# A change to a kernel

A Trainium2 kernel in raw Bass. Each change is traced through the code before it is run; then its result is given, and at the end why.

## The inputs

The reference program's inputs, by name, type and shape:

~~~text
x: float32 [2, 1024, 2048]
ctx_4096: float32 [2, 2048, 2048]
g_xattn: float32 [1]
g_ffn: float32 [1]
L0_xattn_x1_scale: float32 [1]
L0_xattn_x1_zp: float32 [1]
L0_xattn_x2_scale: float32 [1]
L0_xattn_x2_zp: float32 [1]
L0_ffn_U: float32 [2048, 512]
L0_ffn_S: float32 [512]
L0_ffn_V: float32 [2048, 512]
~~~

## The kernel

This version passes the check below. Parts that the changes do not touch are left out, as marked.

~~~python
import concourse.bass as bass
from concourse import mybir
from contextlib import ExitStack
def gated_block_program(nc, x, ctx_in, params, U_t, S, V, out):
    f32, bf16, f16 = mybir.dt.float32, mybir.dt.bfloat16, mybir.dt.float16
    i32, u8 = mybir.dt.int32, mybir.dt.uint8
    ALU, ACT, AX = mybir.AluOpType, mybir.ActivationFunctionType, mybir.AxisListType
    P = 128
    NB, SEQ, D = x.shape
    RANK = V.shape[1]
    KT = D // P
    RT = RANK // P
    W = 512
    HW = 1024
    NQ = D // W
    TB = SEQ // P
    NT = NB * TB
    CK = 2
    CQ = KT // CK
    CB = NQ * CQ
    KS = CQ - 1
    R = 4
    G = 3
# ... lines 24 to 37 left out
    es = ExitStack()
    with es:
        def sb(name, shape, dt):
# ... lines 41 to 62 stand in the diff
        st1 = sb("st1", [P, NQ, 6], f32)
        st2 = sb("st2", [P, R, NQ, 6], f32)
        ln1 = sb("ln1", [P, 2, 10], f32)
        ln2 = sb("ln2", [P, 2, 10], f32)
        r1p = sb("r1p", [P, R, NQ], f32)
        bvec = sb("bvec", [P, R, 2], f32)
        ssq = sb("ssq", [P, 8 + 2 * NQ], f32)
# ... lines 70 to 72 left out
        bank = [es.enter_context(nc.psum_tensor(f"bank{i}", [P, W], f32)) for i in range(8)]
        hs, hT = hbuf[:, 0, :, :], hbuf[:, 1, :, :]
        x_u8 = qn[:, HW:D].bitcast(u8)
        s_all = corr[:, 3 * W:3 * W + RANK]
        v_raw = u_hl[:, :, :, :, :].rearrange("p n r a w -> p (n r) (a w)").bitcast(f32)
        junk = hT.rearrange("p k w -> p (k w)").bitcast(bf16)
        flat2 = lambda a: a.rearrange("p a w -> p (a w)")
        v_room = v_hl[:, :, :, :].rearrange("p k a w -> p k (a w)").bitcast(f32)
# ... lines 81 to 91 stand in the diff
                   (flat2(stage[:, 0, :, :]), flat2(stage[:, 1, :, :])),
                   (flat2(u8r[:, 0:4, :]).bitcast(f32), flat2(u8r[:, 4:8, :]).bitcast(f32))]
        u_half = lambda n, i: u_homes[n][i]
        u_raw = lambda n, r: u_homes[n][r // 2][:, r % 2 * W:(r % 2 + 1) * W]
        (C_R1, C_R2, C_C1, C_C2, C_NC1, C_NC2, _, C_F2, C_TG1, C_TG2, C_AF1, C_AF2, C_A, C_AFF,
# ... lines 97 to 101 left out
        x_in = [[sem(f"x_in{i}_{n}") for n in range(NQ)] for i in range(R)]
# ... lines 103 to 105 left out
        spare_in = {k: sem(f"spare_in_{k}") for k in ("xn", "qn", "corr0", "corr1")}
        v_in = [sem(f"v_in{i}") for i in range(CQ)]
        u_in = [sem(f"u_in{n}") for n in range(NQ)]
        qT_in = sem("qT_in")
        xT_in = [sem(f"xT_in{g}") for g in range(2)]
        hT_in = sem("hT_in")
        hT_written = sem("hT_written")
# ... lines 113 to 119 stand in the diff
        tanh_ready = sem("tanh_ready")
        small = sem("small")
        ratio_ready = sem("ratio_ready")
# ... lines 123 to 126 left out
        ctx_u8_dve = sem("ctx_u8_dve")
        ctx_u8_pool = sem("ctx_u8_pool")
        q2_pool = sem("q2_pool")
# ... lines 130 to 135 stand in the diff
        root1_ready = sem("root1_ready")
        var2_ready = sem("var2_ready")
# ... lines 138 to 142 left out
        t_written = sem("t_written")
        t_read = sem("t_read")
        x1_row = sem("x1_row")
        x1_pre = sem("x1_pre")
        s1_done = sem("s1_done")
        x1_ready = sem("x1_ready")
        st2_ready = sem("st2_ready")
        xn_ready = sem("xn_ready")
        xs_hi = sem("xs_hi")
        xs_lo = sem("xs_lo")
        mm3_half = sem("mm3_half")
# ... lines 154 to 166 left out
        xq = lambda t, n: ring[:, t % R, n * W:(n + 1) * W]
        MIXED = [(6, 0), (6, 1), (7, 0), (6, 2), (6, 3), (7, 1), (7, 2), (7, 3)]
        unit = lambda t, n: G * n + t if t < G else 6 * NQ + MIXED.index((t, n)) if t in (6, 7) else NQ * t + n
# ... lines 170 to 172 left out
        on_dve = lambda c: c in WHOLE or CQ <= c < CB and c % 2 == 1
        act_u8 = lambda c: c + 1 - sum(i <= c for i in WHOLE + POOL_WHOLE)
        dve_count = lambda c: sum(on_dve(i) for i in range(c + 1))
        pool_count = lambda c: c + 1 - dve_count(c)
        unit_bank = lambda t, n: bank[4 * (n % 2) + t] if t < G else bank[(unit(t, n) - NQ * G) % 3]
        colsum_bank = lambda b, n: bank[4 * (n % 2) + 3] if b == 0 else bank[(0, 1, 3, 4)[n]]
        h_bank = lambda u: bank[3 + u % 2]
# ... lines 180 to 186 stand in the diff
        q2_chunk = lambda c: flat2(q2[:, c % CB // CQ, CK * (c % CQ):CK * (c % CQ) + CK, :])
        KORD = [[12, 13, 14, 15, 8, 9, 10, 11], [0, 1, 2, 3, 4, 5, 6, 7]]
        VORD = [k // 2 for g in KORD for k in g[::2]]
        VP = KT // 2
# ... lines 191 to 196 stand in the diff
        for c in range(CB):
            SPOT[c] = (stages[c % NST], stage_in[c % NST], c - NST)
        pair = lambda a: a.rearrange("p (a w) -> p a w", a=CK)
        PLACES = {"stage0": (stage0, stage_in[8]), "stage1": (stage1, stage_in[9]),
                  "xn": (pair(xn[:, :]), spare_in["xn"]), "qn": (pair(qn[:, :].bitcast(f32)), spare_in["qn"]),
                  "corr0": (pair(corr[:, 0:HW]), spare_in["corr0"]), "corr1": (pair(corr[:, HW:D]), spare_in["corr1"])}
# ... lines 203 to 216 left out
        def _(pool):
            def op2(c):
# ... lines 219 to 228 left out
                if b > 0:
                    pool.wait_ge(s1_done, unit(TB * b - 1, n) + 1)
                nc.gpsimd.tensor_scalar(q2_chunk(c), u8r[:, c % NU8, :], C_NC2, 1.0, ALU.add, ALU.mult)\
                    .then_inc(q2_pool, 1)
            def pre_row(t):
                pool.wait_ge(q_u8, part_count(t))
                pool.wait_ge(row_ready, t + 1)
                nc.gpsimd.tensor_scalar(xt(t), xt(t), bvec[:, t % R, 1:2], 1.0, ALU.add, ALU.mult).then_inc(x1_row, 1)
            def pre(t, n):
# ... lines 238 to 251 stand in the diff
            for n in range(NQ - 1):
                for i, c in enumerate(range(CQ * (n + 1), CQ * (n + 2), 2)):
                    op2(c)
                    if n == 0 and i < G:
                        pre_row(i)
                for t in range(G):
                    pre(t, n)
            for t in range(G):
                pre(t, NQ - 1)
            for t in range(G, NT):
# ... lines 262 to 273 stand in the diff
                        pre(t, n)
                elif t == 6:
# ... lines 276 to 280 left out
        def _(sp):
            def load_x(t, n):
                if t >= R:
                    sp.wait_ge(y_stored[t % R][n], 16 * (t // R))
                sp.dma_start(xq(t, n), x_rows[t * P:(t + 1) * P, n * W:(n + 1) * W]).then_inc(x_in[t % R][n], 16)
            def load_chunk(c):
                b, n, i = chunk(c)
                if c >= NST and c - NST in WHOLE:
                    sp.wait_ge(ctx_u8_dve, WHOLE.index(c - NST) + 1)
                elif c >= NST and c - NST in POOL_WHOLE:
                    sp.wait_ge(ctx_u8_pool, POOL_WHOLE.index(c - NST) + 1)
                elif c >= NST:
                    sp.wait_ge(ctx_u8, act_u8(c - NST))
                sp.dma_start(SPOT[c][0], ctx_k[b, :, CK * i:CK * i + CK, n * W:(n + 1) * W]).then_inc(SPOT[c][1], 16)
            def load_v(j):
# ... lines 296 to 302 stand in the diff
                sp.dma_start_transpose(qT_of(t), qn[:, :]).then_inc(qT_in, 16)
            def x_transpose_half(u, g):
                sp.wait_ge(xs_hi, 2 * u + g + 1)
                sp.wait_ge(xs_lo, 2 * u + g + 1)
                if u >= 1:
                    sp.wait_ge(mm3_half, 2 * (u - 1) + g + 1)
                else:
                    sp.wait_ge(s1_done, S1_END(G - 1))
                sp.dma_start_transpose(xT[:, g, :, :, :].rearrange("p a k w -> p (a k) w"),
                                       flat2(xs[:, g, :, :])).then_inc(xT_in[g], 16)
            def x_transpose(u):
                x_transpose_half(u, 0)
                x_transpose_half(u, 1)
            def h_transpose(u):
                sp.wait_ge(h_hi, u + 1)
# ... lines 318 to 325 stand in the diff
            def store(u, n):
                if NQ * u + n == NQ * NT - 1:
                    for h in range(2):
                        o = n * W + h * W // 2
                        sp.wait_ge(y_ready, NQ * NT + h)
                        sp.dma_start(out_rows[u * P:(u + 1) * P, o:o + W // 2], ring[:, u % R, o:o + W // 2])\
                            .then_inc(y_stored[u % R][n], 16)
                    return
                sp.wait_ge(y_ready, NQ * u + n + 1)
                sp.dma_start(out_rows[u * P:(u + 1) * P, n * W:(n + 1) * W], xq(u, n)).then_inc(y_stored[u % R][n], 16)
            def turn(u, h=True, x=None, x_last=None):
# ... lines 337 to 422 left out
            for n in range(NQ):
                store(4, n)
            for n in range(NQ):
                load_x(8, n)
            h_transpose(6)
            turn(5, False)
            q_transpose(8)
            h_transpose(7)
# ... lines 431 to 448 stand in the diff
        @block.tensor
        def _(pe):
            def q_pieces(t, h):
# ... lines 452 to 461 stand in the diff
                    pe.wait_ge(q2_dve, dve_count(c))
                else:
                    pe.wait_ge(q2_pool, pool_count(c))
            def colsum(n, k0=0, k1=KT):
                if k0 == 0 and n >= 2:
                    pe.wait_ge(corr_ready, n - 1)
# ... lines 468 to 479 stand in the diff
                else:
                    pe.wait_ge(h_hi, TB - 1 + n - 2)
                    pe.wait_ge(h_lo, TB - 1 + n - 2)
                for a in range(CK):
                    mm = nc.tensor.matmul(colsum_bank(1, n)[:, :], ones_h[:, :], k_sums(n)[:, a * W:(a + 1) * W],
                                          start=(a == 0), stop=(a == CK - 1))
                mm.then_inc(colsum_done, 1)
            def s1_part(t, n, k0=0, k1=KT):
                i = unit(t, n)
                if k0 == 0:
                    if t < G:
                        if n == 0:
                            pe.wait_ge(t_read, 2 * t + 1)
                        if n >= 2:
                            pe.wait_ge(x1_ready, unit(t, n - 2) + 1)
                    else:
                        if n == 0:
                            pe.wait_ge(qT_in, 16 * (t - G + 1))
                        if i < NQ * G + 3:
                            pe.wait_ge(x1_ready, unit(i - NQ * G, 2) + 1)
                        else:
                            pe.wait_ge(x1_ready, i - 2)
                        if t == TB and n == 0:
                            pe.wait_ge(corr_ready, 2 * NQ - 1)
                for k in range(k0, k1):
                    if t < G and n == 0 and k == KT // 2:
                        pe.wait_ge(t_read, 2 * t + 2)
                    mm = nc.tensor.matmul(unit_bank(t, n)[:, :], qT_of(t)[:, k, :], q2[:, n, k, :],
                                          start=(k == 0), stop=(k == KT - 1))
                if k1 == KT:
                    mm.then_inc(s1_done, 1)
# ... lines 511 to 516 stand in the diff
                elif u == 1:
                    pe.wait_ge(x1_ready, unit(0, NQ - 1) + 1)
                    pe.wait_ge(norm_ready, 1)
# ... lines 520 to 526 left out
                for g in range(2):
# ... lines 528 to 537 left out
                    for a, k in enumerate(KORD[g]):
                        if u == 0 and a % 2 == 0:
                            pe.wait_ge(split_lo, VORD.index(k // 2) + 1)
                        mm = nc.tensor.matmul(h_bank(u)[:, :], xT[:, g, 0, k % 8, :], v_hl[:, k, 1, :],
                                              start=False, stop=(g == 1 and a == 7))
                    mm.then_inc(mm3_half, 1)
            def x_pieces(g):
                pe.wait_ge(xs_hi, 2 * X_PE + g + 1)
                pe.wait_ge(xs_lo, 2 * X_PE + g + 1)
                for half in range(2):
                    if 2 * g + half < 3:
                        pe.wait_ge(x1_ready, S1_END(TB - 1) - (2, 1, 0)[2 * g + half])
                    else:
# ... lines 551 to 566 stand in the diff
                    pe.wait_ge(hT_copied, H_PE.index(u) + 1)
                else:
                    pe.wait_ge(hT_in, 16 * h_dma(u))
                for n in range(NQ):
                    i = NQ * u + n
                    if i < 2:
                        pe.wait_ge(x1_ready, unit(1 + i, NQ - 1) + 1)
# ... lines 574 to 578 left out
                    if u == 0:
                        pe.wait_ge(split_hi, VP + RT * (n + 1))
                    t_hi, t_lo = hT_of(u)[:, 0:RT, :], hT_of(u)[:, RT:2 * RT, :]
                    if i == NQ * NT - 1:
                        for h in range(2):
# ... lines 584 to 586 left out
                            dst, w = y_bank(i + h)[:, o:o + W // 2], u_hl[:, n, :, :, o:o + W // 2]
# ... lines 588 to 590 left out
                            for r in range(RT):
                                mm = nc.tensor.matmul(dst, t_hi[:, r, :], w[:, r, 1, :], start=False, stop=(r == RT - 1))
# ... lines 593 to 597 left out
                    for r in range(RT):
                        if u == 0:
                            pe.wait_ge(split_lo, VP + RT * n + r + 1)
                        mm = nc.tensor.matmul(y_bank(i)[:, :], t_hi[:, r, :], u_hl[:, n, r, 1, :],
                                              start=False, stop=(r == RT - 1))
                    mm.then_inc(y_done, 1)
            def norm_sums(g):
                c0, c1 = 8 * g, 8 * g + 8
                pe.wait_ge(sq_done, c1)
                if g == 0:
                    pe.wait_ge(corr_ready, NQ - 1)
                    dst = bank[3][:, c0:c1]
                else:
                    pe.wait_ge(corr_ready, NQ)
                    dst = bank[7][:, c0:c1]
# ... lines 613 to 673 left out
            mm4(7)
            s1_part(8, 0)
            colsum_of_sums(3)
            for n in range(1, NQ):
# ... lines 678 to 689 stand in the diff
            def op1(c):
                act.wait_ge(SPOT[c][1], LANDED[c])
                if c >= NU8 and c < CB or c >= CB + NU8:
                    if on_dve(c - NU8):
                        act.wait_ge(q2_dve, dve_count(c - NU8))
                    else:
                        act.wait_ge(q2_pool, pool_count(c - NU8))
# ... lines 697 to 708 left out
            def op2(t):
                if t < G:
                    for h in range(2):
                        act.wait_ge(q_u8, part_count(t, h))
                        if h == 1:
                            act.wait_ge(qn_ready, part_count(t, 0))
                        nc.scalar.activation(qn[:, h * HW:(h + 1) * HW], x_u8[:, h * HW:(h + 1) * HW], ACT.Identity,
                                             bias=C_NC1, accum_out=r1p[:, t % R, h:h + 1]).then_inc(qn_ready, 1)
                else:
                    act.wait_ge(q_u8, part_count(t))
                    if t >= R:
                        act.wait_ge(row_ready, t - R + 1)
                    nc.scalar.activation(qn[:, :], x_u8, ACT.Identity, bias=C_NC1,
                                         accum_out=r1p[:, t % R, 0:1]).then_inc(qn_ready, 1)
# ... lines 723 to 729 stand in the diff
            def root2(u):
                act.wait_ge(var2_ready, u + 1)
                nc.scalar.activation(ln2[:, u % 2, 3:4], ln2[:, u % 2, 1:2], ACT.Sqrt, bias=C_EPS).then_inc(root2_ready, 1)
            def weight_root(g):
                w0, w1 = GROUPS[g]
                act.wait_ge(norm_total, g + 1)
                nc.scalar.activation(wsc[:, 1, w0:w1], wsc[:, 0, w0:w1], ACT.Sqrt).then_inc(norm_root, 1)
# ... lines 737 to 742 stand in the diff
                    act.wait_ge(xT_in[g], 16 * x_dma(u - 1))
                nc.scalar.activation(xs[:, g, 0, :], xhalf(u, g), ACT.Identity, bias=bias, scale=scale).then_inc(xs_hi, 1)
            def x_hi(u):
                x_hi_half(u, 0)
                x_hi_half(u, 1)
            def hid_hi(u):
                act.wait_ge(mm3_half, 2 * u + 2)
                if u - 1 in H_PE:
                    act.wait_ge(hT_written, H_PE.index(u - 1) + 1)
                elif u > 0:
                    act.wait_ge(hT_in, 16 * h_dma(u - 1))
                else:
                    act.wait_ge(s1_done, S1_END(G - 1))
                nc.scalar.activation(hs[:, 0:RT, :].rearrange("p k w -> p (k w)"), h_bank(u)[:, :], ACT.Copy, scale=HS)\
                    .then_inc(h_hi, 1)
# ... lines 758 to 921 left out
            hid_hi(7)
            stream(30, 32)
            root1(9)
            for n in range(NQ - 1):
                column_correction(1, n)
            op2(9)
# ... lines 928 to 946 stand in the diff
            smalls = [0]
            def step(ins):
# ... lines 949 to 976 left out
            def sums1(t):
                for n in range(NQ):
                    dve.wait_ge(x_in[t % R][n], 16 * (t // R + 1))
                    ins = nc.vector.bn_stats(st1[:, n, :], xq(t, n))
                ins.then_inc(st_done, 1)
            def variance1(t):
                mean, var, neg, _, half_var = [ln1[:, t % 2, i:i + 1] for i in range(5)]
                dve.wait_ge(st_done, t + 1)
                nc.vector.bn_aggr(ln1[:, t % 2, 0:2], st1[:, :, :]).then_inc(var1_ready, 1)
                dve.wait_ge(var1_ready, t + 1)
                early(ts(neg, mean, -1.0, None, ALU.mult))
                early(ts(half_var, var, EPS, -0.5, ALU.add, ALU.mult))
            def quantise(t):
# ... lines 990 to 995 left out
                step(ts(bias, neg, scale, P_Z1, ALU.mult, ALU.add))
                if 0 < t <= G:
                    dve.wait_ge(t_written, 2 * t)
                elif t > G:
                    dve.wait_ge(qT_in, 16 * (t - G))
                if t == R:
# ... lines 1002 to 1007 stand in the diff
                           ALU.mult, ALU.add).then_inc(q_u8, 1)
                else:
                    ts(x_u8, xt(t), scale, bias, ALU.mult, ALU.add).then_inc(q_u8, 1)
            def row_correction(t):
                dve.wait_ge(qn_ready, part_count(t))
                if t >= R:
                    dve.wait_ge(x1_row, t - R + 1)
                if t < G:
                    ins = ts(bvec[:, t % R, 1:2], r1p[:, t % R, 0:1], r1p[:, t % R, 1:2], C_AF2, ALU.add, ALU.mult)
                else:
                    ins = ts(bvec[:, t % R, 1:2], r1p[:, t % R, 0:1], C_AF2, None, ALU.mult)
                ins.then_inc(row_ready, 1)
            def op2(c):
                if c in WHOLE:
                    dve.wait_ge(SPOT[c][1], LANDED[c])
                    if c >= NU8:
                        dve.wait_ge(q2_dve, dve_count(c - NU8))
                    ts(u8r[:, c % NU8, :], flat2(SPOT[c][0]), C_R2, P_Z2, ALU.mult, ALU.add).then_inc(ctx_u8_dve, 1)
                    dve.wait_ge(ctx_u8_dve, WHOLE.index(c) + 1)
                else:
                    dve.wait_ge(ctx_u8, act_u8(c))
                ts(q2_chunk(c), u8r[:, c % NU8, :], C_NC2, None, ALU.add).then_inc(q2_dve, 1)
            def x1_unit(t, n):
                i = unit(t, n)
                dve.wait_ge(x1_pre, i + 1)
                dve.wait_ge(s1_done, i + 1)
                stt(xq(t, n), unit_bank(t, n)[:, :], C_A, xq(t, n), ALU.mult, ALU.add).then_inc(x1_ready, 1)
                dve.wait_ge(x1_ready, i + 1)
                nc.vector.bn_stats(st2[:, t % R, n, :], xq(t, n)).then_inc(st2_ready, 1)
# ... lines 1037 to 1045 stand in the diff
                dve.wait_ge(var2_ready, u + 1)
                early(ts(neg, mean, -1.0, None, ALU.mult))
                early(ts(half_var, var, EPS, -0.5, ALU.add, ALU.mult))
            def scale2(u):
# ... lines 1050 to 1055 left out
                ts(bias, neg, scale, None, ALU.mult).then_inc(ln2_ready, 1)
            def stats2(u):
                variance2(u)
                scale2(u)
            def x_lo_half(u, g):
                mean, scale = ln2[:, u % 2, 0:1], ln2[:, u % 2, 8:9]
                if 2 * u + g > 0:
                    dve.wait_ge(xs_lo, 2 * u + g)
                if u == TB and g == 0:
                    dve.wait_ge(colsum_done, 2 * NQ)
                if u == 6 and g == 0:
                    dve.wait_ge(ctx_u8, act_u8(XN_CHUNK))
                ts(xn[:, :], xhalf(u, g), mean, scale, ALU.subtract, ALU.mult).then_inc(xn_ready, 1)
                dve.wait_ge(xn_ready, 2 * u + g + 1)
                dve.wait_ge(xs_hi, 2 * u + g + 1)
                tt(xs[:, g, 1, :], xn[:, :], xs[:, g, 0, :], ALU.subtract).then_inc(xs_lo, 1)
            def x_lo(u):
                x_lo_half(u, 0)
                x_lo_half(u, 1)
# ... lines 1075 to 1080 left out
            def hid_lo(u):
                dve.wait_ge(h_hi, u + 1)
                flat = lambda a: a.rearrange("p k w -> p (k w)")
                stt(flat(hs[:, RT:2 * RT, :]), h_bank(u)[:, :], HS, flat(hs[:, 0:RT, :]), ALU.mult, ALU.subtract)\
                    .then_inc(h_lo, 1)
# ... lines 1086 to 1098 left out
            def y_unit(u, n):
                i = NQ * u + n
                if i == NQ * NT - 1:
                    for h in range(2):
                        o = h * W // 2
                        dve.wait_ge(y_done, i + 1 + h)
                        stt(xq(u, n)[:, o:o + W // 2], y_bank(i + h)[:, o:o + W // 2], cy[:, n:n + 1],
                            xq(u, n)[:, o:o + W // 2], ALU.mult, ALU.add).then_inc(y_ready, 1)
                    return
                dve.wait_ge(y_done, i + 1)
                stt(xq(u, n), y_bank(i)[:, :], cy[:, n:n + 1], xq(u, n), ALU.mult, ALU.add).then_inc(y_ready, 1)
            def y_units(u):
                for n in range(NQ):
                    y_unit(u, n)
# ... lines 1113 to 1301 left out
            y_unit(7, 2)
            row_correction(9)
            y_unit(7, 3)
            sums1(10)
            variance1(10)
# ... lines 1307 to 1340 stand in the diff
    import numpy as _np
    import concourse.bacc as _bacc
# ... lines 1343 to 1346 left out
    S = _np.asarray(inputs['L0_ffn_S'])
# ... lines 1348 to 1361 left out
~~~

## The check

Each version is built for the chip and then run in the instruction-level simulator with its race detector on. The run must end, and the outputs must be finite and agree with the reference within bounds. A version can fail by a data race, a semaphore race, a deadlock, NaN or inf, wrong values, a read of memory that it has not written, or a refusal by the build. The simulator fills memory that was never written with NaN and refuses most reads of bytes that still belong to an earlier tile. The race detector takes semaphore waits and drains, with what follows from them, as order. Queue order serves between TensorE's matmuls and transposes, except in the row-tile case below; on another engine it does not order a compute instruction's write after an earlier compute instruction's read, whatever the distance. It also counts as data races, when nothing orders them, two engines on one PSUM bank and 32-partition quadrant, reads included; two matmuls from different row tiles of one tiling mode into one bank and quadrant; and two Pool instructions in which different Q7 cores both read or both write the same 16 partitions, the cores being counted from each operand's start partition. A wait on an engine's compute instruction covers its earlier compute instructions. Most reads of SBUF or PSUM bytes last written under another tensor's name are refused, padding included.

## Change 1, to the kernel above

~~~diff
--- before.py
+++ after.py
@@ -41,22 +41,21 @@
             return es.enter_context(nc.sbuf_tensor(name, shape, dt))
         def sem(name):
             return es.enter_context(nc.semaphore(name))
-        q2 = sb("q2", [P, NQ, KT, W], bf16)
+        q2 = sb("q2", [P, NQ, KT, W], f16)
         v_hl = sb("v_hl", [P, KT, 2, W], f16)
         u_hl = sb("u_hl", [P, NQ, RT, 2, W], f16)
         ring = sb("ring", [P, R, D], f32)
         corr = sb("corr", [P, D], f32)
-        qn = sb("qn", [P, D], bf16)
-        qT = sb("qT", [P, 2, KT, P], bf16)
+        qn = sb("qn", [P, D], f16)
+        qT = sb("qT", [P, 2, KT, P], f16)
         xn = sb("xn", [P, HW], f32)
         xs = sb("xs", [P, 2, 2, HW], f16)
         xT = sb("xT", [P, 2, 2, KT // 2, P], f16)
         hbuf = sb("hbuf", [P, 2, 2 * RT, P], f16)
         stage = sb("stage", [P, 2, CK, W], f32)
         u8r = sb("u8r", [P, NU8, CK * W], u8)
-        ident_b = sb("ident_b", [P, P], bf16)
+        ident = sb("ident", [P, P], f16)
         ones_f = sb("ones_f", [P, P], f32)
-        ones_b = sb("ones_b", [P, P], bf16)
         ones_h = sb("ones_h", [P, P], f16)
         par = sb("par", [P, 6 + RT], f32)
         const = sb("const", [P, 24], f32)
@@ -81,11 +80,11 @@
         q2_room = q2[:, :, :, :].rearrange("p n k w -> p n (k w)").bitcast(f32)\
             .rearrange("p n (s a w) -> p n s a w", s=4, a=CK)
         stages = [v_room[:, CK * i:CK * i + CK, :] for i in range(8)] + [stage[:, i, :, :] for i in range(2)]
-        xT_q = lambda g: xT[:, g, :, :, :].rearrange("p a k w -> p (a k) w").bitcast(bf16)
+        xT_q = lambda g: xT[:, g, :, :, :].rearrange("p a k w -> p (a k) w")
         q_in = {0: qT[:, 1, :, :], 1: xT_q(0), 2: xT_q(1)}
         qT_of = lambda t: q_in[t] if t < G else qT[:, (t + 1) % 2, :, :]
-        h_home = {5: qT[:, 1, 0:2 * RT, :].bitcast(f16), 7: qT[:, 0, 0:2 * RT, :].bitcast(f16),
-                  NT - 1: qT[:, 1, 0:2 * RT, :].bitcast(f16)}
+        h_home = {5: qT[:, 1, 0:2 * RT, :], 7: qT[:, 0, 0:2 * RT, :],
+                  NT - 1: qT[:, 1, 0:2 * RT, :]}
         hT_of = lambda u: h_home.get(u, hT)
         u_homes = [(qn[:, :].bitcast(f32), flat2(qT[:, 1, :, :]).bitcast(f32)),
                    (flat2(v_raw[:, 3 * NQ:3 * NQ + 2, :]), flat2(v_raw[:, 3 * NQ + 2:KT, :])),
@@ -113,7 +112,6 @@
         hT_copied = sem("hT_copied")
         xT_written = sem("xT_written")
         xT_copied = sem("xT_copied")
-        ident_free = sem("ident_free")
         y_stored = [[sem(f"y_stored{i}_{n}") for n in range(NQ)] for i in range(R)]
         setup_ready = sem("setup_ready")
         ident_ready = sem("ident_ready")
@@ -130,6 +128,12 @@
         q2_dve = sem("q2_dve")
         colsum_done = sem("colsum_done")
         k_summed = sem("k_summed")
+        t_made = sem("t_made")
+        t1_made = sem("t1_made")
+        t4_made = sem("t4_made")
+        s_made = sem("s_made")
+        p_done = sem("p_done")
+        p_read = sem("p_read")
         corr_ready = sem("corr_ready")
         st_done = sem("st_done")
         var1_ready = sem("var1_ready")
@@ -180,7 +184,6 @@
         x_dma = lambda u: u + 1 - (u > X_PE)
         x_bank = lambda g, half: bank[(2 * g + half) % 3]
         h_dma = lambda u: u + 1 - sum(v <= u for v in H_PE)
-        ident_h = ident_b[:, :].bitcast(f16)
         y_bank = lambda i: bank[5 + i % 3]
         k_sums = lambda n: xn[:, 0:W].bitcast(f16) if n == 0 else xs[:, n // 3, (n - 1) % 2, :]
         chunk = lambda c: (c // CB, c % CB // CQ, c % CQ)
@@ -191,6 +194,24 @@
         GROUPS = ((0, 1), (1, NQ + 1))
         xhalf = lambda t, g: ring[:, t % R, (1 - g) * HW:(2 - g) * HW]
         S1_END = lambda t: unit(t, NQ - 1) + 1
+        PAIRS = [(t, t + 1) for t in range(TB + 2, NT, 2)]
+        KH = KT // 2
+        first_of = {a: p for p, (a, _) in enumerate(PAIRS)}
+        second_of = {b: p for p, (_, b) in enumerate(PAIRS)}
+        P1, P2, P6, P5, P7, P3, P4 = range(7)
+        NP = 7
+        pdone = lambda q, k: NP * q + k + 1
+        pbank = lambda q, k: bank[({P2: 2, P5: 1, P3: 1}.get(k, 0) - q) % 3]
+        a_part = lambda t, h: qT_of(t)[:, KH * h:KH * h + KH, :]
+        b_part = lambda n, h: q2[:, n, KH * h:KH * h + KH, :]
+        s_room = [xn[:, 0:W].bitcast(f16), qn[:, 0:HW], xn[:, W:HW].bitcast(f16), qn[:, HW:D]]
+        s_part = lambda i: s_room[i].rearrange("p (k w) -> p k w", k=KH)
+        t2_room = [stage[:, :, :, :].rearrange("p s a w -> p (s a w)").bitcast(f16),
+                   flat2(u8r[:, :, :]).bitcast(f16)]
+        t1_room = xT[:, :, :, :, :].rearrange("p g a k w -> p (g a k w)")
+        t4_room = xs[:, :, :, :].rearrange("p g a w -> p (g a w)")
+        t_part = lambda room: room.rearrange("p (k w) -> p k w", k=KH)
+        k_piece = lambda flat, c, size: flat[:, c * size:(c + 1) * size]
         stage0, stage1 = stages[8:10]
         room = [q2_room[:, 3, i, :, :] for i in range(4)]
         SPOT, used = {}, {}
@@ -238,14 +259,13 @@
                 pool.wait_ge(x1_row, t + 1)
                 pool.wait_ge(corr_ready, NQ * (t // TB) + n + 1)
                 nc.gpsimd.tensor_tensor(xq(t, n), xq(t, n), corr[:, n * W:(n + 1) * W], ALU.add).then_inc(x1_pre, 1)
-            nc.gpsimd.memset(ident_b[:, :], 0.0).then_inc(setup_ready, 1)
+            nc.gpsimd.memset(ident[:, :], 0.0).then_inc(setup_ready, 1)
             nc.gpsimd.memset(ones_f[:, :], 1.0).then_inc(setup_ready, 1)
-            nc.gpsimd.memset(ones_b[:, :], 1.0).then_inc(setup_ready, 1)
+            nc.gpsimd.memset(ones_h[:, :], 1.0).then_inc(setup_ready, 1)
             nc.gpsimd.memset(C_EPS, EPS).then_inc(setup_ready, 1)
             pool.wait_ge(setup_ready, 4)
-            nc.gpsimd.affine_select(out=ident_b[:, :], in_=ident_b[:, :], compare_op=ALU.not_equal, fill=1.0,
+            nc.gpsimd.affine_select(out=ident[:, :], in_=ident[:, :], compare_op=ALU.not_equal, fill=1.0,
                                     base=0, pattern=[[-1, P]], channel_multiplier=1).then_inc(ident_ready, 1)
-            nc.gpsimd.memset(ones_h[:, :], 1.0).then_inc(setup_ready, 1)
             for c in range(CQ):
                 if not on_dve(c):
                     op2(c)
@@ -262,12 +282,6 @@
                 if t == TB:
                     for c in range(CB, 2 * CB):
                         op2(c)
-                if t == G:
-                    pool.wait_ge(t_written, 2 * G)
-                    nc.gpsimd.memset(ident_h, 0.0).then_inc(ident_free, 1)
-                    pool.wait_ge(ident_free, 1)
-                    nc.gpsimd.affine_select(out=ident_h, in_=ident_h, compare_op=ALU.not_equal, fill=1.0, base=0,
-                                            pattern=[[-1, P]], channel_multiplier=1).then_inc(ident_ready, 1)
                 if t not in (6, 7):
                     pre_row(t)
                     for n in range(NQ):
@@ -296,7 +310,9 @@
                 sp.dma_start(v_raw[:, 2 * j:2 * j + 2, :], V_k[:, 2 * j:2 * j + 2, :]).then_inc(v_in[j], 16)
             def q_transpose(t):
                 sp.wait_ge(qn_ready, part_count(t))
-                if t > G:
+                if t >= PAIRS[1][0]:
+                    sp.wait_ge(p_done, 2 * NP * ((t - PAIRS[0][0]) // 2))
+                elif t > G:
                     sp.wait_ge(s1_done, S1_END(t - 2 if t > G + 1 else 0))
                 if t in (TB, TB + 1):
                     sp.wait_ge(y_done, NQ * (6 if t == TB else 8))
@@ -318,8 +334,10 @@
                 sp.wait_ge(h_lo, u + 1)
                 if u == 0:
                     sp.wait_ge(sq_done, 16)
-                if u in h_home:
-                    sp.wait_ge(s1_done, S1_END({7: 7, NT - 1: NT - 2}[u]))
+                if u == NT - 1:
+                    sp.wait_ge(p_done, 2 * NP * len(PAIRS))
+                elif u in h_home:
+                    sp.wait_ge(s1_done, S1_END(u))
                 elif u >= 1:
                     sp.wait_ge(y_done, NQ * {6: 5, 8: 7}.get(u, u))
                 sp.dma_start_transpose(hT_of(u), hs.rearrange("p k w -> p (k w)")).then_inc(hT_in, 16)
@@ -431,18 +449,52 @@
             turn(6, False)
             q_transpose(9)
             turn(7, False)
+            def stores(u):
+                for n in range(NQ):
+                    store(u, n)
+            def loads(t):
+                for n in range(NQ):
+                    load_x(t, n)
             q_transpose(10)
             x_transpose(8)
             x_transpose(9)
             h_transpose(8)
-            for u in range(TB, NT - 2):
-                if u + 3 < NT:
-                    q_transpose(u + 3)
-                x_transpose(u + 2)
-                turn(u)
-            h_transpose(NT - 1)
-            turn(NT - 2, False)
-            turn(NT - 1, False)
+            q_transpose(11)
+            for n in range(NQ):
+                store(8, n)
+                load_x(12, n)
+            h_transpose(9)
+            for a, b in PAIRS:
+                more = b + 2 < NT
+                x_transpose_half(a, 0)
+                x_transpose_half(a, 1)
+                store(a - 1, 0)
+                store(a - 1, 1)
+                if more:
+                    load_x(b + 2, 0)
+                store(a - 1, 2)
+                store(a - 1, 3)
+                if more:
+                    load_x(b + 2, 1)
+                x_transpose_half(b, 0)
+                if more:
+                    load_x(b + 2, 2)
+                    load_x(b + 2, 3)
+                x_transpose_half(b, 1)
+                if more:
+                    q_transpose(a + 2)
+                h_transpose(a)
+                if more:
+                    q_transpose(b + 2)
+                else:
+                    h_transpose(b)
+                for n in range(NQ):
+                    store(a, n)
+                    if a + 4 < NT:
+                        load_x(a + 4, n)
+                if more:
+                    h_transpose(b)
+            stores(NT - 1)
             for i in range(R):
                 for n in range(NQ):
                     sp.wait_ge(y_stored[i][n], 16 * (NT // R + (i == R - 1 and n == NQ - 1)))
@@ -452,10 +504,10 @@
                 if t == 2:
                     pe.wait_ge(t_read, h + 1)
                 pe.wait_ge(qn_ready, part_count(t, h))
-                dst = bank[4 + 2 * (t % 2) + h][:, :].bitcast(bf16)
+                dst = bank[4 + 2 * (t % 2) + h][:, :].bitcast(f16)
                 for k in range(8):
                     mm = nc.tensor.transpose(dst[:, k * P:(k + 1) * P], qn[:, (8 * h + k) * P:(8 * h + k + 1) * P],
-                                             ident_b[:, :])
+                                             ident[:, :])
                 mm.then_inc(t_written, 1)
             def need_chunk(c):
                 if on_dve(c):
@@ -468,12 +520,11 @@
                 for k in range(k0, k1):
                     if k % CK == 0:
                         need_chunk(CQ * n + k // CK)
-                    mm = nc.tensor.matmul(colsum_bank(0, n)[:, :], ones_b[:, :], q2[:, n, k, :],
+                    mm = nc.tensor.matmul(colsum_bank(0, n)[:, :], ones_h[:, :], q2[:, n, k, :],
                                           start=(k == 0), stop=(k == KT - 1))
                 if k1 == KT:
                     mm.then_inc(colsum_done, 1)
             def colsum_of_sums(n):
-                pe.wait_ge(setup_ready, 5)
                 pe.wait_ge(k_summed, KS * (n + 1))
                 if n < 2:
                     pe.wait_ge(xT_copied, 4)
@@ -511,6 +562,49 @@
             def s1(t):
                 for n in range(NQ):
                     s1_part(t, n)
+            def product(q, k):
+                p, j = divmod(q, 2)
+                a, b = PAIRS[p]
+                n0, n1 = 2 * j, 2 * j + 1
+                left, right = {P1: (a_part(a, 0), b_part(n0, 0)), P5: (s_part(0), t_part(t1_room)),
+                               P6: (s_part(1), t_part(t2_room[j])), P3: (s_part(2), b_part(n1, 1)),
+                               P7: (s_part(3), b_part(n1, 0)), P2: (a_part(a, 1), b_part(n0, 1)),
+                               P4: (a_part(b, 1), t_part(t4_room))}[k]
+                if k == P1:
+                    pe.wait_ge(qT_in, 16 * (b - G + 1))
+                    if q == 0:
+                        pe.wait_ge(x1_ready, S1_END(a - 1))
+                    else:
+                        pe.wait_ge(p_read, pdone(q - 1, P2))
+                elif k == P2:
+                    if q > 0:
+                        pe.wait_ge(p_read, pdone(q - 1, P3))
+                elif k == P6:
+                    pe.wait_ge(s_made, 4 * p + 2)
+                    pe.wait_ge(t_made, 4 * j + 4)
+                    pe.wait_ge(p_read, pdone(q, P1))
+                elif k == P5:
+                    if q > 0:
+                        pe.wait_ge(p_read, pdone(q - 1, P4))
+                elif k == P7:
+                    pe.wait_ge(s_made, 4 * p + 4)
+                    pe.wait_ge(p_read, pdone(q, P6))
+                elif k == P3:
+                    pe.wait_ge(p_read, pdone(q, P5))
+                else:
+                    pe.wait_ge(p_read, pdone(q, P7))
+                for i in range(KH):
+                    if i % 2 == 0 and k == P5:
+                        pe.wait_ge(t1_made, 4 * q + i // 2 + 1)
+                    elif i % 2 == 0 and k == P4:
+                        pe.wait_ge(t4_made, 4 * q + i // 2 + 1)
+                    mm = nc.tensor.matmul(pbank(q, k)[:, :], left[:, i, :], right[:, i, :],
+                                          start=(i == 0 and k in (P1, P2, P5)), stop=(i == KH - 1),
+                                          skip_group_check=k in (P6, P7, P4, P3))
+                mm.then_inc(p_done, 1)
+            def quad(q):
+                for k in range(NP):
+                    product(q, k)
             def mm3(u):
                 if u == 0:
                     pe.wait_ge(corr_ready, NQ - 1)
@@ -551,16 +645,16 @@
                         pe.wait_ge(xT_copied, 1)
                     dst = x_bank(g, half)[:, :].bitcast(f16)
                     for k in range(8):
-                        mm = nc.tensor.transpose(dst[:, k * P:(k + 1) * P], xs[:, g, half, k * P:(k + 1) * P], ident_h)
+                        mm = nc.tensor.transpose(dst[:, k * P:(k + 1) * P], xs[:, g, half, k * P:(k + 1) * P], ident[:, :])
                     mm.then_inc(xT_written, 1)
             def h_pieces(u):
                 if u == H_PE[0]:
-                    pe.wait_ge(ident_ready, 2)
+                    pe.wait_ge(ident_ready, 1)
                 pe.wait_ge(h_hi, u + 1)
                 pe.wait_ge(h_lo, u + 1)
                 dst = h_bank(u)[:, :].bitcast(f16)
                 for k in range(2 * RT):
-                    mm = nc.tensor.transpose(dst[:, k * P:(k + 1) * P], hs[:, k, :], ident_h)
+                    mm = nc.tensor.transpose(dst[:, k * P:(k + 1) * P], hs[:, k, :], ident[:, :])
                 mm.then_inc(hT_written, 1)
             def mm4(u):
                 if u in H_PE:
@@ -678,12 +772,15 @@
                 s1_part(8, n)
             s1(9)
             mm3(8)
-            s1(10)
-            for u in range(TB, NT - 1):
-                mm3(u + 1)
-                mm4(u)
-                if u + 3 < NT:
-                    s1(u + 3)
+            mm3(9)
+            mm4(8)
+            for p, (a, b) in enumerate(PAIRS):
+                quad(2 * p)
+                quad(2 * p + 1)
+                mm4(a - 1)
+                mm3(a)
+                mm3(b)
+                mm4(a)
             mm4(NT - 1)
         @block.scalar
         def _(act):
@@ -723,7 +820,7 @@
             def qT_half(t, h):
                 act.wait_ge(t_written, 2 * t + h + 1)
                 nc.scalar.activation(qT_of(t)[:, 8 * h:8 * h + 8, :].rearrange("p k w -> p (k w)"),
-                                     bank[4 + 2 * (t % 2) + h][:, :].bitcast(bf16), ACT.Copy).then_inc(t_read, 1)
+                                     bank[4 + 2 * (t % 2) + h][:, :].bitcast(f16), ACT.Copy).then_inc(t_read, 1)
             def root1(t):
                 act.wait_ge(var1_ready, t + 1)
                 nc.scalar.activation(ln1[:, t % 2, 3:4], ln1[:, t % 2, 1:2], ACT.Sqrt, bias=C_EPS).then_inc(root1_ready, 1)
@@ -737,6 +834,8 @@
             def x_hi_half(u, g):
                 scale, bias = ln2[:, u % 2, 8:9], ln2[:, u % 2, 9:10]
                 act.wait_ge(ln2_ready, u + 1)
+                if u in first_of and g == 0:
+                    act.wait_ge(p_done, 2 * NP * (first_of[u] + 1))
                 if u - 1 == X_PE:
                     act.wait_ge(xT_written, 2 * g + 2)
                 elif u > 0:
@@ -928,19 +1027,28 @@
             column_correction(1, 3)
             root1(10)
             op2(10)
+            root1(11)
             root2(8)
             x_hi(8)
             root2(9)
             x_hi(9)
             hid_hi(8)
-            for u in range(TB, NT - 1):
-                if u + 2 < NT:
-                    root2(u + 2)
-                    x_hi(u + 2)
-                if u + 3 < NT:
-                    root1(u + 3)
-                    op2(u + 3)
-                hid_hi(u + 1)
+            op2(11)
+            hid_hi(9)
+            for a, b in PAIRS:
+                more = b + 2 < NT
+                root2(a)
+                x_hi(a)
+                root2(b)
+                x_hi(b)
+                if more:
+                    root1(a + 2)
+                    op2(a + 2)
+                hid_hi(a)
+                if more:
+                    root1(b + 2)
+                    op2(b + 2)
+                hid_hi(b)
         @block.vector
         def _(dve):
             ts, stt, tt = nc.vector.tensor_scalar, nc.vector.scalar_tensor_tensor, nc.vector.tensor_tensor
@@ -1002,6 +1110,8 @@
                     dve.wait_ge(split_lo, VP + RT)
                 if t == TB:
                     dve.wait_ge(ctx_u8, act_u8(QN_CHUNK))
+                if t in first_of and first_of[t] > 0:
+                    dve.wait_ge(p_done, pdone(2 * first_of[t] - 1, P7))
                 if t < G:
                     for h in range(2):
                         ts(x_u8[:, h * HW:(h + 1) * HW], ring[:, t % R, h * HW:(h + 1) * HW], scale, bias,
@@ -1037,9 +1147,70 @@
             def x1_units(t, ns):
                 for n in ns:
                     x1_unit(t, n)
+            def t2_and_t3(j):
+                n0, n1 = 2 * j, 2 * j + 1
+                if j == 0:
+                    dve.wait_ge(q2_pool, pool_count(2 * CB - 1))
+                    dve.wait_ge(s1_done, S1_END(PAIRS[0][0] - 1))
+                for c in range(2):
+                    b12, b22 = [k_piece(flat2(b_part(n1, h)), c, 2 * HW) for h in range(2)]
+                    tt(b12, b22, b12, ALU.subtract).then_inc(t_made, 1)
+                for c in range(2):
+                    dve.wait_ge(t_made, 4 * j + c + 1)
+                    tt(k_piece(t2_room[j], c, 2 * HW), k_piece(flat2(b_part(n1, 0)), c, 2 * HW),
+                       k_piece(flat2(b_part(n0, 0)), c, 2 * HW), ALU.add).then_inc(t_made, 1)
+            def t1(q, c0, c1):
+                p, j = divmod(q, 2)
+                for c in range(c0, c1):
+                    if c == 0:
+                        dve.wait_ge(t_made, 4 * j + 4)
+                        if j == 0:
+                            dve.wait_ge(mm3_half, 2 * PAIRS[p][0])
+                        else:
+                            dve.wait_ge(p_done, pdone(q - 1, P5))
+                    tt(k_piece(t1_room, c, HW), k_piece(flat2(b_part(2 * j + 1, 1)), c, HW),
+                       k_piece(t2_room[j], c, HW), ALU.subtract).then_inc(t1_made, 1)
+            def t4(q, c0, c1):
+                p, j = divmod(q, 2)
+                for c in range(c0, c1):
+                    if c == 0:
+                        dve.wait_ge(t_made, 4 * j + 4)
+                        if j == 0:
+                            for g in range(2):
+                                dve.wait_ge(xT_in[g], 16 * x_dma(PAIRS[p][0] - 1))
+                        else:
+                            dve.wait_ge(p_done, pdone(q - 1, P4))
+                    tt(k_piece(t4_room, c, HW), k_piece(flat2(b_part(2 * j, 1)), c, HW),
+                       k_piece(t2_room[j], c, HW), ALU.subtract).then_inc(t4_made, 1)
+            def s_sums(p):
+                a, b = PAIRS[p]
+                A11, A12, A21, A22 = [flat2(a_part(t, h)) for t in (a, b) for h in range(2)]
+                S1, S2, S4, S3 = s_room
+                dve.wait_ge(qT_in, 16 * (b - G + 1))
+                dve.wait_ge(xs_lo, 2 * a)
+                tt(S1, A21, A22, ALU.add).then_inc(s_made, 1)
+                dve.wait_ge(s_made, 4 * p + 1)
+                tt(S2, S1, A11, ALU.subtract).then_inc(s_made, 1)
+                dve.wait_ge(s_made, 4 * p + 2)
+                tt(S4, A12, S2, ALU.subtract).then_inc(s_made, 1)
+                tt(S3, A11, A21, ALU.subtract).then_inc(s_made, 1)
+            def add_product(q, k):
+                p, j = divmod(q, 2)
+                a, b = PAIRS[p]
+                t, n = {P1: (a, 0), P5: (b, 1), P6: (a, 1), P3: (a, 1), P7: (b, 1), P2: (a, 0), P4: (b, 0)}[k]
+                n += 2 * j
+                if k in (P3, P7, P2):
+                    dve.wait_ge(p_read, pdone(q, {P3: P6, P7: P5, P2: P1}[k]))
+                else:
+                    dve.wait_ge(x1_pre, unit(t, n) + 1)
+                dve.wait_ge(p_done, pdone(q, k))
+                stt(xq(t, n), pbank(q, k)[:, :], C_A, xq(t, n), ALU.mult, ALU.add).then_inc(p_read, 1)
+                if k in (P3, P7, P2, P4):
+                    dve.wait_ge(p_read, pdone(q, k))
+                    nc.vector.bn_stats(st2[:, t % R, n, :], xq(t, n)).then_inc(st2_ready, 1)
             def variance2(u):
                 mean, var, neg, _, half_var = [ln2[:, u % 2, i:i + 1] for i in range(5)]
-                dve.wait_ge(st2_ready, S1_END(u))
+                dve.wait_ge(st2_ready, S1_END(u) - (u in first_of))
                 if u >= 2:
                     dve.wait_ge(xs_hi, 2 * (u - 1))
                 nc.vector.bn_aggr(ln2[:, u % 2, 0:2], st2[:, u % R, :, :]).then_inc(var2_ready, 1)
@@ -1307,34 +1478,88 @@
             quantise(10)
             x1_unit(8, 0)
             row_correction(10)
-            x1_units(8, (1, 2, 3))
+            x1_unit(8, 1)
+            sums1(11)
+            x1_unit(8, 2)
+            variance1(11)
+            x1_unit(8, 3)
             stats2(8)
-            x_lo(8)
-            x1_units(9, range(NQ))
+            x_lo_half(8, 0)
+            x1_unit(9, 0)
+            x_lo_half(8, 1)
+            x1_units(9, (1, 2, 3))
             stats2(9)
             x_lo(9)
+            quantise(11)
             hid_lo(8)
-            x1_units(10, (0, 1))
-            sums1(11)
-            x1_unit(10, 2)
-            for u in range(TB, NT):
-                if u + 2 < NT:
-                    x1_unit(u + 2, 3)
-                    stats2(u + 2)
-                    if u + 3 < NT:
-                        variance1(u + 3)
-                        quantise(u + 3)
-                    x_lo(u + 2)
-                    if u + 3 < NT:
-                        row_correction(u + 3)
-                if u + 1 < NT:
-                    hid_lo(u + 1)
-                y_units(u)
-                if u + 3 < NT:
-                    x1_units(u + 3, (0, 1))
-                    if u + 4 < NT:
-                        sums1(u + 4)
-                    x1_unit(u + 3, 2)
+            t2_and_t3(0)
+            t2_and_t3(1)
+            t4(0, 0, 4)
+            hid_lo(9)
+            y_unit(8, 0)
+            t1(0, 0, 2)
+            y_unit(8, 1)
+            t1(0, 2, 4)
+            s_sums(0)
+            y_unit(8, 2)
+            row_correction(11)
+            y_unit(8, 3)
+            for p, (a, b) in enumerate(PAIRS):
+                q = 2 * p
+                more = b + 2 < NT
+                add_product(q, P1)
+                add_product(q, P2)
+                add_product(q, P6)
+                add_product(q, P5)
+                t1(q + 1, 0, 2)
+                add_product(q, P7)
+                t1(q + 1, 2, 4)
+                add_product(q, P3)
+                add_product(q, P4)
+                q += 1
+                add_product(q, P1)
+                t4(q, 0, 2)
+                add_product(q, P2)
+                t4(q, 2, 4)
+                add_product(q, P6)
+                add_product(q, P5)
+                add_product(q, P7)
+                add_product(q, P3)
+                stats2(a)
+                add_product(q, P4)
+                x_lo(a)
+                y_unit(a - 1, 0)
+                stats2(b)
+                y_unit(a - 1, 1)
+                y_unit(a - 1, 2)
+                x_lo_half(b, 0)
+                y_unit(a - 1, 3)
+                x_lo_half(b, 1)
+                if more:
+                    sums1(a + 2)
+                    variance1(a + 2)
+                    quantise(a + 2)
+                    row_correction(a + 2)
+                    sums1(b + 2)
+                    variance1(b + 2)
+                hid_lo(a)
+                if more:
+                    quantise(b + 2)
+                    t4(q + 1, 0, 4)
+                hid_lo(b)
+                if more:
+                    t1(q + 1, 0, 2)
+                y_unit(a, 0)
+                if more:
+                    t1(q + 1, 2, 4)
+                y_unit(a, 1)
+                if more:
+                    s_sums(p + 1)
+                y_unit(a, 2)
+                if more:
+                    row_correction(b + 2)
+                y_unit(a, 3)
+            y_units(NT - 1)
 _SCALARS = ['L0_xattn_x1_scale', 'L0_xattn_x2_scale', 'L0_xattn_x1_zp', 'L0_xattn_x2_zp', 'g_xattn', 'g_ffn']
 _OUTS = [((2, 1024, 2048), 'float32')]
 def kernel(**inputs):
~~~

### Trace

1. The hunks in order.
- Buffers: `q2`, `qn`, `qT` and `ident` become f16. `ones_b` goes, and `ones_h` serves all column sums.
- Views: the bitcasts on `xT_q` and `h_home` go.
- Semaphores: `ident_free` goes. `t_made`, `t1_made`, `t4_made`, `s_made`, `p_done`, `p_read` come.
- Helpers: `PAIRS`, `pdone`, `pbank` (banks 0-2), and rooms in `xn`, `qn`, `stage`, `u8r`, `xT`, `xs`.
- Pool: `ones_h` is set early and the identity rebuild goes.
- SP: `q_transpose` and `h_transpose` wait on `p_done`, with a new tail over pairs.
- PE: f16 transposes, `product`/`quad`, a new tail.
- ACT: `x_hi_half` waits on `p_done`, with a new tail.
- DVE: a new wait in `quantise`, then `t2_and_t3`, `t1`, `t4`, `s_sums`, `add_product`, a changed `variance2` wait and a new tail.

2. Constants. D=2048, so KT=16, NQ=4, TB=8, NT=16, CB=32. `PAIRS = [(10,11),(12,13),(14,15)]`, KH=8, and `pdone(q,k)=7q+k+1` in the order P1,P2,P6,P5,P7,P3,P4.

3. Algebra. T3 is B22-B12 in place, T2 is T3+B11, `t1` gives B22-T2 = B12-B11, and `t4` gives B21-T2. S1=A21+A22, S2=S1-A11, S4=A12-S2, S3=A11-A21. The base bank collects P1, P6, P7, P4, and the P5 bank collects P5, P3. (a,n0)=P1+P2; (a,n1)=(P1+P6)+(P5+P3); (b,n1)=P5+(P1+P6+P7); (b,n0)=P1+P6+P7+P4, with T4 negated. That is Winograd's form. Operands are integers of at most about 1020 in magnitude, exact in f16. The values agree.

4. PSUM groups. `start` is set only on the first matmul of P1, P2 and P5, each in its own bank. The Trainium skill's PSUM page says `first_mm` clears a whole bank's bits, and no other open group shares these banks. q=0 uses base 0, P2 in 2, P5 in 1; q=1 uses base 2, P2 in 1, P5 in 0. Bank 2 at q=1 waits `pdone(0,P2)`, bank 1 waits `pdone(0,P3)`, bank 0 waits `pdone(0,P4)`. P6, P7, P4 and P3 each wait for the DVE read of the bank's preceding sum. At q=0, `x1_ready` 40 frees banks 0-2. No collision.

5. Does T3 overwrite `q2` under a reader? `dve.wait_ge(s1_done, S1_END(PAIRS[0][0] - 1))` is 40, so tiles 8 and 9 are done, and `q2_pool` covers the Pool writes. `stage` holds 4096 f16 elements per partition, matching KH*W; `u8r` does for NU8=8, whose line is left out. T2 piece c waits `t_made` 4j+c+1. Closed.

6. `xs` and `xT` as rooms. `t4(0)` waits for tile 9's two transposes. `t1(0)` waits `mm3_half` 20, which is `mm3(9)`. `x_hi_half(10,0)` waits `p_done` 14, so P4 and P5 of both quads are finished before `xs` is rewritten, and `xT` follows through `xs_hi`. `t1(1)` waits `pdone(0,P5)`=4 and `t4(1)` waits `pdone(0,P4)`=7. Closed.

7. `qn` and `xn` as rooms. `s_sums(0)` waits `qT_in` 144, which is tile 11's transpose, and `xs_lo` 20. `quantise(12)` waits `pdone(1,P7)`=12, past both readers of S2 and S3. `x_lo(10)` writes `xn` after `add_product(1,P3)` and `add_product(1,P4)`, whose waits cover P5 and P3. `q_transpose(12)` and `q_transpose(13)` wait `p_done` 14. Closed.

8. Deadlock in pair 0? SP stores tile 9 after `x_transpose_half(10,1)`. DVE reaches `y_unit(9,3)` after `x_lo_half(11,0)`, which needs `x_hi_half(11,0)`, which needs only tile 10's transpose. `load_x(13,*)` then feeds `sums1(13)`. `q_transpose(12)` frees `quantise(13)`. `h_transpose(10)` needs `hid_lo(10)`, issued before `quantise(13)`. `q_transpose(13)` feeds `s_sums(1)` before `y_unit(10,2)`. `h_transpose(11)` feeds `mm4(11)` after `quad(3)`. No cycle in the printed lines.

9. `ones_h` and `ident`. Pool waits `setup_ready` 4 before `affine_select`, so `ident_ready` 1 covers both. The removed wait of 5 guarded the old late memset. The first waits on `ident_ready` are in left-out lines.

10. Count `st2_ready`. Tiles 0 to 9 give 40. `add_product` adds one for each of P2, P7, P3, P4. Quad 0: P2 (10,0) makes 41, P7 (11,1) 42, P3 (10,1) 43, P4 (11,0) 44. Quad 1: P2 (10,2) makes 45, P7 (11,3) 46, P3 (10,3) 47. Then `stats2(10)` is issued, and P4 (11,2) makes 48 afterwards.

11. Is the new wait in `variance2(10)` enough? It reads `dve.wait_ge(st2_ready, S1_END(u) - (u in first_of))`. `unit(10,3)` is 4*10+3=43, `S1_END(10)` is 44, less one is 43. The last statistic of tile 10 is increment 47. A wait for 43 passes once quad 0's P3 statistic is finished. For `variance2(11)` the value is 48, which is right.

12. Does another wait cover increment 47? The DVE sequence is `dve.wait_ge(p_read, pdone(q, k))` for P3, `nc.vector.bn_stats(st2[:, t % R, n, :], xq(t, n)).then_inc(st2_ready, 1)` with t=10, n=3, then the wait for 43, then `dve.wait_ge(xs_hi, 2 * (u - 1))`, which is 18 and long met, then `bn_aggr(..., st2[:, u % R, :, :])`. The `p_read` wait precedes `bn_stats` and does not cover it. `bn_aggr` reads `st2[:, 2, 3, :]` directly behind its writer. (10,2) is covered by later `p_read` waits; (10,3) is not.

13. Does the engine order that pair? The Trainium skill's VectorE page says the DRAIN does not make a same-engine read-after-write safe: with no semaphore between two consecutive DVE ops, a read may be stale. The detector takes waits and drains as order, and neither stands here. Pairs 1 and 2 repeat it: `variance2(12)` waits 51 where 55 is needed, and `variance2(14)` waits 59 where 63 is needed.

14. Weighing. Product algebra, banks, rooms and queue order close. The one fault is the tile-10 `bn_aggr` behind an unawaited `bn_stats`, present on every schedule and first met at the end of quad 1. The values may still be right in the simulator, so the forecast is a data race report on `st2`.

Verdict before the run: it fails with a data race (chance of passing: 4 in 100).

### Result

The version failed with a data race.

~~~text
RaceCondition: Single-core race (core 0)
READ(st2) without proper synchronization with prior op WRITE(st2) which is DVE instruction #564, but this READ is only synchronized with DVE instructions through #563.
Prior Instruction I-5933 : DVE BNStats wait:S[p_read]>=13 out=[dt.float32@st2_set+66:[[96, 128], [1, 6]]] in=[dt.float32@ring_set+5632:[[8192, 128], [1, 512]]]  update:S[st2_ready]++1
Current Instruction I-5936 : DVE BNStatsAggregate wait:S[xs_hi]>=18 out=[dt.float32@ln2_set:[[20, 128], [1, 2]]] in=[dt.float32@st2_set+48:[[96, 128], [1, 24]]]  update:S[var2_ready]++1
~~~

## Trying a fix

Steps 10 to 13 found this fault. The message's WRITE, #564, is the `bn_stats` of (10,3), increment 47 of `st2_ready`; the READ, synchronized only through #563, is `variance2(10)`'s `bn_aggr`. The wait must ask for 47, and for 55 and 63 in the later pairs.

~~~diff
--- before.py
+++ after.py
@@ -1211,5 +1211,5 @@
             def variance2(u):
                 mean, var, neg, _, half_var = [ln2[:, u % 2, i:i + 1] for i in range(5)]
-                dve.wait_ge(st2_ready, S1_END(u) - (u in first_of))
+                dve.wait_ge(st2_ready, S1_END(u + 1) - 1 if u in first_of else S1_END(u))
                 if u >= 2:
                     dve.wait_ge(xs_hi, 2 * (u - 1))
~~~

For tiles 10, 12 and 14 the wait becomes 47, 55 and 63, exactly the statistics issued before `stats2(a)`; the P4 statistic of the second tile comes later and is not asked for, so the wait cannot block. Other tiles keep their counts. Reports stop at the first race, so a fault in the later pairs or the tail may still be hidden; the printed waits there appear to close. Chance of passing: 82 in 100.

The patched version passed the check.

The pass confirms the counts 47, 55 and 63, since tiles 10, 12 and 14 all run through the changed line; the patched version was not run on a chip. It cures the fault. The wait names the last statistic that `bn_aggr` reads and adds no more order than that, and the pair products stay whole. The later pairs and the tail, which the forecast left in doubt, showed no second fault. For the check, no other printed wait needs mending.

## Why change 1 failed

The rule comes from the check and the message: queue order on DVE does not order a read after a write, so a wait that covers the writer, or a drain, must stand between them. Here no other wait covers it, so the wait on `st2_ready` must reach the writer's own increment. Before the change, `unit` ran tile by tile from tile 8 on and `S1_END(u)` named that increment.

A chip may be exposed too: the stale reads that step 13 cites were between two consecutive DVE ops with no semaphore between them, and `bn_aggr` follows its `bn_stats` in that way. This exact pair was not run on a chip.

The trace in hindsight. The forecast was right, by the reported cause. Steps 10 to 12 decided it: the recount of `st2_ready`, with `p_read` and `xs_hi` shown not to cover the writer; step 13 supplied the rule. One clause of step 8 is too narrow: `x_hi_half(11,0)` does not need only tile 10's transpose, since it also waits `ln2_ready` 12. `stats2(11)` stands ahead of `x_lo_half(11,0)` in the DVE order and supplies it, so the conclusion of no cycle is unaffected. The patched version's pass settles, for the simulator, the doubts over banks, rooms, queue order and values in steps 3 to 8. Step 5 took NU8=8 and step 9 the first `ident_ready` waits from left-out lines. The repeats at tiles 12 and 14 in step 13 were not reported; the repaired line removes them as well.

To carry over. When a change interleaves the producers of two tiles on one counting semaphore, recount the increments in the new issue order and check that each consumer's wait reaches at least its last producer's own increment, on the same VectorE queue too, unless another wait or a drain covers that producer.
